# A change to a kernel

A Trainium2 kernel in Tile. Each change is traced through the code before it is run; then its result is given, and at the end why.

## The inputs

From the reference program:

~~~python
kernel_name = 'mk_gnn_resnorm_d4_gnn_r32_69cb88'
~~~

The reference program's inputs, by name, type and shape:

~~~text
x: float32 [3125, 128]
src: int32 [103125]
dst: int32 [103125]
edge_weight: float32 [103125]
L0_gnn_weight: float32 [128, 128]
L0_gnn_b: float32 [128]
L1_gnn_W: float32 [128, 128]
L1_gnn_att_src: float32 [4, 32]
L1_gnn_att_dst: float32 [4, 32]
L1_gnn_gat_bias: float32 [128]
L1_gnn_skip_W: float32 [128, 128]
L1_gnn_skip_b: float32 [128]
L1_gnn_ln_g: float32 [128]
L1_gnn_ln_b: float32 [128]
L2_gnn_Wq: float32 [128, 128]
L2_gnn_Wk: float32 [128, 128]
L2_gnn_Wv: float32 [128, 128]
L2_gnn_Wo: float32 [128, 128]
L3_gnn_w1_l: float32 [128, 256]
L3_gnn_w1_r: float32 [128, 256]
L3_gnn_b1: float32 [256]
L3_gnn_w2_l: float32 [256, 128]
L3_gnn_w2_r: float32 [256, 128]
L3_gnn_b2: float32 [128]
~~~

## The kernel

This version passes the check below. Parts that the changes do not touch are left out, as marked.

~~~python
from contextlib import ExitStack, contextmanager, nullcontext
import concourse.bass as bass
from concourse import mybir
from concourse.masks import make_identity
from concourse._compat import with_exitstack
F32 = mybir.dt.float32
BF16 = mybir.dt.bfloat16
F16 = mybir.dt.float16
F32R = mybir.dt.float32r
I32 = mybir.dt.int32
AF = mybir.ActivationFunctionType
OP = mybir.AluOpType
AX = mybir.AxisListType
PSUM = bass.MemoryType.PSUM
P = 128
N = 3125
NB = 25
NP = NB * P
# ... lines 19 to 28 left out
H, C = 4, 32
# ... lines 30 to 34 left out
):
    nc = tc.nc
    cst = ctx.enter_context(tc.tile_pool(name="cst", bufs=1))
# ... lines 38 to 41 left out
    ident = cst.tile([P, P], F32, name="ident")
    make_identity(nc, ident)
# ... lines 44 to 59 left out
    with ExitStack() as st:
# ... lines 61 to 87 left out
        nc.vector.tensor_tensor(
            away, spare[:, None, :].to_broadcast([P, KC // G, G]),
# ... lines 90 to 106 left out
        for s, a in enumerate((l1_as, l1_ad)):
            for h in range(H):
                nc.scalar.dma_start(att[h * C : (h + 1) * C, s, h : h + 1], a[h, :].rearrange("(c o) -> c o", o=1))
# ... lines 110 to 120 left out
        for s in range(KC // G):
            kr = kps.tile([P, G * P], F32, name="kr")
            wr_ps = kps.tile([P, G * P], F32, name="wr_ps")
            for q in range(G):
                c = s * G + q
                cols = slice(q * P, (q + 1) * P)
                nc.tensor.transpose(kr[:, cols], key[:, c : c + 1].to_broadcast([P, P]), ident)
                nc.tensor.transpose(wr_ps[:, cols], w_f[:, c : c + 1].to_broadcast([P, P]), ident)
# ... lines 129 to 149 left out
            for q in range(G):
# ... lines 151 to 154 left out
                for e in adds:
                    tc.declare_no_dep(d.ins, e.ins, reason="rows differ within a group")
# ... lines 157 to 165 left out
    def transposed(ps, o, i):
        for b0, n in GB:
            t = ps.tile([P, 512], F32, name="tr")
            for k in range(n):
                nc.tensor.transpose(t[:, k * P : (k + 1) * P], i[:, b0 + k, :], ident)
            copy(o[:, b0 * P : (b0 + n) * P], t[:, : n * P])
    def added_back(ps, o, i, plus):
        for b0, n in GB:
            t = ps.tile([P, 512], F32, name="tr")
            for k in range(n):
                nc.tensor.transpose(t[:, k * P : (k + 1) * P], i[:, (b0 + k) * P : (b0 + k + 1) * P], ident)
# ... lines 177 to 191 left out
    def layer_norm(o, i):
        with tc.tile_pool(name="ln", bufs=1) as lp:
# ... lines 194 to 205 left out
    with ExitStack() as st:
        fp = st.enter_context(tc.tile_pool(name="fp0", bufs=1))
        cp = st.enter_context(tc.tile_pool(name="cp0", bufs=2))
# ... lines 209 to 214 left out
        rows = table[0 : NP * NP, :].rearrange("(i p j) t -> i p (j t)", p=P, j=NP)
        for i in range(NB):
            cw = cp.tile([P, NP, 2], F32, name="cw")
            after_all(nc.sync.dma_start(cw.rearrange("p j t -> p (j t)"), rows[i]), adds)
            for k, (c, n) in enumerate(CH):
                nc.tensor.matmul(acc[:, k, :n], nm[:, i, :], cw[:, c : c + n, 1], start=(i == 0), stop=(i == NB - 1))
            cc = cp.tile([P, NP], F32, name="cc")
            nc.scalar.activation(cc, cw[:, :, 0], AF.Copy, accum_out=deg[:, i : i + 1])
# ... lines 223 to 228 left out
    with ExitStack() as st:
# ... lines 230 to 232 left out
        with tc.tile_pool(name="fp1", bufs=1) as fp, tc.tile_pool(name="ps1", bufs=4, space=PSUM) as ps:
# ... lines 234 to 241 left out
            nc.vector.tensor_tensor(r, r, both[:, None, :].to_broadcast([P, NB, P]), OP.add)
            wide = fp.tile([P, H, P], F32, name="wide")
            for h in range(H):
                nc.vector.tensor_copy(wide[:, h, :], att[:, 0, h : h + 1].to_broadcast([P, P]))
# ... lines 246 to 250 left out
        cp = st.enter_context(tc.tile_pool(name="cp1", bufs=2))
# ... lines 252 to 254 left out
        def counts(i):
            cc = cp.tile([P, NP], F32, name="cc")
            nc.sync.dma_start(cc, cd[i])
            own = cc[:, i * P : (i + 1) * P]
            nc.vector.tensor_tensor(own, own, ident, OP.add)
            no = cp.tile([P, NP], BF16, name="no")
# ... lines 261 to 263 left out
        def weights(i, h, cc, no, z):
            t = cp.tile([P, NP], F32, name="t")
# ... lines 266 to 272 left out
            e = cp.tile([P, NP], F32, name="e")
# ... lines 274 to 278 left out
        def gather(h, e, acc):
            for b0, n in GB:
                tr = ps.tile([P, 512], F32, name="tr")
                for k in range(n):
                    nc.tensor.transpose(tr[:, k * P : (k + 1) * P], e[:, (b0 + k) * P : (b0 + k + 1) * P], ident)
                eT = sp.tile([P, 512], F32, name="eT", bufs=4)
                nc.scalar.copy(eT[:, : n * P], tr[:, : n * P])
                for k in range(n):
                    b = b0 + k
                    nc.tensor.matmul(
                        acc[h * C : (h + 1) * C, :P], nm[:, b, h * C : (h + 1) * C], eT[:, k * P : (k + 1) * P],
                        start=(b == 0), stop=(b == NB - 1),
                    )
        def finish(i, z, acc):
# ... lines 293 to 295 left out
            nc.tensor.transpose(tr[:, :P], aT, ident)
            nc.vector.tensor_scalar(z, z, 1e-16, None, OP.add)
            nc.vector.reciprocal(z, z)
            for h in range(H):
                o = r[:, i, h * C : (h + 1) * C]
                nc.vector.scalar_tensor_tensor(o, tr[:, h * C : (h + 1) * C], z[:, h : h + 1], o, OP.mult, OP.add)
# ... lines 302 to 315 left out
    nc.vector.tensor_tensor(r, r, g_row[:, None, :].to_broadcast([P, NB, P]), OP.mult)
    nc.vector.tensor_tensor(r, r, b_row[:, None, :].to_broadcast([P, NB, P]), OP.add)
# ... lines 318 to 320 left out
    with ExitStack() as st:
# ... lines 322 to 324 left out
        with tc.tile_pool(name="fp2", bufs=1) as fp, tc.tile_pool(name="ps2", bufs=4, space=PSUM) as ps:
# ... lines 326 to 332 left out
        cp = st.enter_context(tc.tile_pool(name="cp2", bufs=2))
# ... lines 334 to 337 left out
        for i in range(NB):
            cc = cp.tile([P, NP], F32, name="cc")
            nc.sync.dma_start(cc, cd[i])
            no = cp.tile([P, NP], BF16, name="no")
            nc.gpsimd.tensor_scalar(no, cc, 0.0, -BIG, OP.is_equal, OP.mult)
            t = cp.tile([P, NP], F32, name="t")
# ... lines 344 to 359 left out
            ct = cp.tile([P, NB, P], F32, name="ct")
            for b0, n in GB:
                tr = ps.tile([P, 512], F32, name="tr")
                for k in range(n):
                    nc.tensor.transpose(tr[:, k * P : (k + 1) * P], cc[:, (b0 + k) * P : (b0 + k + 1) * P], ident)
                copy(ct[:, b0 : b0 + n, :].rearrange("p b d -> p (b d)"), tr[:, : n * P])
            nc.sync.dma_start(ctd[:, :, i * P : (i + 1) * P].rearrange("b p d -> p b d"), ct)
            for b0, n in GB:
                tr = ps.tile([P, 512], F32, name="tr")
                for k in range(n):
                    nc.tensor.transpose(tr[:, k * P : (k + 1) * P], t[:, (b0 + k) * P : (b0 + k + 1) * P], ident)
# ... lines 371 to 378 left out
    with ExitStack() as st:
        fp = st.enter_context(tc.tile_pool(name="fp3", bufs=1))
        cp = st.enter_context(tc.tile_pool(name="cp3", bufs=3))
# ... lines 382 to 387 left out
        for b0, n in GB:
            t = ps.tile([P, 512], F32, name="tr")
            for k in range(n):
                nc.tensor.transpose(t[:, k * P : (k + 1) * P], rdeg[:, b0 + k : b0 + k + 1].to_broadcast([P, P]), ident)
            copy(rdr[:, b0 * P : (b0 + n) * P], t[:, : n * P])
        def mean(o, i):
            acc = ap.tile([P, len(CH), 512], F32, name="acc")
            for b in range(NB):
                ct = cp.tile([P, NP], F32, name="ct")
                nc.sync.dma_start(ct, ctd[b])
                for k, (c, n) in enumerate(CH):
                    nc.tensor.matmul(acc[:, k, :n], i[:, b, :], ct[:, c : c + n], start=(b == 0), stop=(b == NB - 1))
            for k, (c, n) in enumerate(CH):
                nc.vector.tensor_tensor(o[:, c : c + n], acc[:, k, :n], rdr[:, c : c + n], OP.mult)
        xT = fp.tile([P, NP], F32, name="xT")
        transposed(ps, xT, x)
        aT = fp.tile([P, NP], F32, name="aT")
        mean(aT, x)
        uT = fp.tile([P, 2, NP], F32, name="uT")
        for f in range(2):
            for c, n in CH:
                t = ps.tile([P, 512], F32, name="tr")
                nc.tensor.matmul(t[:, :n], w1l[:, f * P : (f + 1) * P], aT[:, c : c + n], start=True, stop=False)
                nc.tensor.matmul(t[:, :n], w1r[:, f * P : (f + 1) * P], xT[:, c : c + n], start=False, stop=True)
                nc.scalar.activation(uT[:, f, c : c + n], t[:, :n], AF.Relu, bias=b1[:, f : f + 1])
        for b0, n in GB:
            t = ps.tile([P, 512], F32, name="tr")
            for k in range(n):
                for f in range(2):
                    nc.tensor.matmul(
                        t[:, k * P : (k + 1) * P], uT[:, f, (b0 + k) * P : (b0 + k + 1) * P], w2l[:, f, :],
                        start=(f == 0), stop=(f == 1),
                    )
            copy(nm[:, b0 : b0 + n, :].rearrange("p b d -> p (b d)"), t[:, : n * P])
        vT = fp.tile([P, NP], F32, name="vT")
        for c, n in CH:
            t = ps.tile([P, 512], F32, name="tr")
            for f in range(2):
                nc.tensor.matmul(t[:, :n], w2r[:, f, :], uT[:, f, c : c + n], start=(f == 0), stop=(f == 1))
            copy(vT[:, c : c + n], t[:, :n])
        mean(aT, nm)
        nc.vector.tensor_tensor(aT, aT, vT, OP.add)
        nc.scalar.activation(aT, aT, AF.Sigmoid, bias=b2)
        added_back(ps, r, aT, x)
    layer_norm(x, r)
    nc.sync.dma_start(out[0 : NF * P, :].rearrange("(b p) d -> p b d", p=P), x[:, 0:NF, :])
    nc.sync.dma_start(out[NF * P : N, :], x[0:NR, NF, :])
ER = 816
EW = 256
WN = 5
NW = 640
NG = 5
BW = 16
KW = WN * NB
NBT = NW // BW
# ... lines 443 to 449 stand in the diff
UP = 2.0**60
WS = 2.0**15
GM = 40.0
IG = [(0, 12), (12, 13)]
QG = [(0, 12), (12, 13)]
GN = 13
LN = N - (NB - 1) * P
GT = [(0, 4), (4, 4), (8, 4), (12, 4), (16, 4), (20, 2), (22, 2), (24, 1)]
NE = N + 1
CN = [(c, min(512, NE - c)) for c in range(0, NE, 512)]
CW = NE - 3 * 512
SN = [[(0, 512), (512, 512), (1024, 512)], [(0, 398), (398, 398), (796, 398), (1194, 395)]]
@with_exitstack
def fast_path(
    ctx, tc, flag, x_in, src, dst, ew, l0_w, l0_b, l1_w, l1_as, l1_ad, l1_gb, l1_sw, l1_sb, l1_g, l1_b,
    l2_wq, l2_wk, l2_wv, l2_wo, l3_w1l, l3_w1r, l3_b1, l3_w2l, l3_w2r, l3_b2, out,
):
    nc = tc.nc
    cst = ctx.enter_context(tc.tile_pool(name="f_cst", bufs=1))
    dram = ctx.enter_context(tc.tile_pool(name="f_dram", bufs=1, space=bass.MemoryType.DRAM))
    ctd = dram.tile([NB, P, NP], BF16, name="f_ctd")
    wd = dram.tile([NP, NP], F32, name="wd")
    ident = cst.tile([P, P], F32, name="f_ident")
    ident_b = cst.tile([P, P], BF16, name="ident_b")
    ones = cst.tile([P, P], F32, name="ones")
    nc.vector.memset(ones, 1.0)
    x = cst.tile([P, NB, P], F32, name="f_x")
    deg = cst.tile([P, NB], F32, name="f_deg")
    good = cst.tile([P, 5], F32, name="good")
    whole = cst.tile([P, 4], F32, name="whole")
    m_all = cst.tile([P, 1], F32, name="m_all")
    nc.vector.memset(m_all, 0.0)
    rr = [0]
    def copy(o, i):
        rr[0] ^= 1
        if rr[0]:
            nc.scalar.copy(o, i)
        else:
            nc.vector.tensor_copy(o, i)
    def load(name, ap, shape):
        t = cst.tile(shape, F32, name=name)
        with tc.issue_after(x_load.ins):
            nc.sync.dma_start(t, ap)
        return t
    def row(name, v, n):
# ... lines 495 to 507 left out
    zps = zero.enter_context(tc.tile_pool(name="f_zps", bufs=1, space=PSUM))
# ... lines 509 to 514 left out
    cps = three.enter_context(tc.tile_pool(name="f_cps", bufs=3, space=PSUM))
# ... lines 516 to 519 left out
    with ExitStack() as st:
# ... lines 521 to 533 left out
        make_identity(nc, ident)
# ... lines 535 to 548 left out
        prep.append(nc.vector.tensor_copy(diff[:, 0:1], ident[:, 0:1]))
        prep.append(nc.vector.tensor_tensor(diff[:, 1:], ident[:, 1:], ident[:, 0 : P - 1], OP.subtract))
# ... lines 551 to 554 left out
        prep.append(nc.vector.tensor_copy(ident_b, ident))
# ... lines 556 to 565 left out
        dk = zps.tile([P, RR + 1], F32, name="dk", tag="acc0")
# ... lines 567 to 573 left out
        def first_rows(g0, g1):
# ... lines 575 to 578 left out
            g = slice(g0, g1)
            nc.vector.tensor_tensor(
                less[:, g], wr[:, g, 0:RR], thr[:, g, None].to_broadcast([P, n, RR]), OP.is_lt
# ... lines 582 to 616 left out
    def keys_of(kid, kic, wei):
        k_ = ep.tile([P, 4, P], BF16, name="k_")
        w_ = ep.tile([P, 2, P], F32, name="w_", bufs=2)
        t = cps.tile([P, 4, P], F32, name="t", tag="cw")
        for h in range(2):
            nc.tensor.transpose(t[:, h, :], kid[:, h * P : (h + 1) * P], ident)
            last = nc.tensor.transpose(t[:, 2 + h, :], kic[:, h * P : (h + 1) * P], ident)
        nc.scalar.copy(k_, t)
        t = cps.tile([P, 4, P], F32, name="t", tag="cw")
        for h in range(2):
            with tc.issue_after(last.ins):
                tip["t"] = nc.tensor.transpose(t[:, h, :], wei[:, h * P : (h + 1) * P], ident)
        nc.scalar.activation(w_, t[:, 0:2, :], AF.Copy, scale=WS)
        return k_, w_
    def each(i, h):
        return i[:, h, :].rearrange("p (b w) -> p b w", w=BW)
    def pairs(i, h):
        return each(i, h)[:, :, :, None].to_broadcast([P, P // BW, BW, 2])
    def spread_keys(k_, w_):
        kd2 = kp.tile([P, P // BW, 2, BW, 2], BF16, name="kd2")
        kc2 = kp.tile([P, P // BW, 2, BW, 2], BF16, name="kc2")
        w2 = [kp.tile([P, P // BW, 2, BW, 2], F16, name=f"w2_{s}") for s in range(2)]
# ... lines 639 to 648 left out
    def second_parts(kd2, kc2, w2, wt):
        for h in range(2):
            tip["keys"] = nc.scalar.copy(w2[1][:, :, h, :, :], pairs(wt, h))
        return kd2, kc2, w2, wt
    tip = {}
    @contextmanager
    def behind(*names):
        with ExitStack() as st:
            for n in names:
                if n in tip:
                    st.enter_context(tc.issue_after(tip[n].ins))
            yield
# ... lines 661 to 676 left out
    for s, a in enumerate((l1_as, l1_ad)):
        for h in range(H):
            with tc.issue_after(x_load.ins):
                nc.sync.dma_start(att[h * C : (h + 1) * C, s * H + h : s * H + h + 1], a[h, :].rearrange("(c o) -> c o", o=1))
# ... lines 681 to 700 left out
    def products_of_weights():
        nc.gpsimd.tensor_tensor(both, gb_row, sb_row, OP.add)
        tw = {}
        for name, w in (("l1", l1_wt), ("q", wqt), ("k", wkt), ("v", wvt)):
            t = zps.tile([P, P], F32, name="trw", tag="acc3")
            nc.tensor.transpose(t, w, ident)
            tw[name] = ep.tile([P, P], F32, name="tw_" + name)
            nc.scalar.copy(tw[name], t)
        t = zps.tile([P, P], F32, name="trw", tag="acc3")
        nc.tensor.matmul(t[:, 0 : 2 * H], tw["l1"], att, start=True, stop=True)
        nc.scalar.copy(watt, t[:, 0 : 2 * H])
        t = zps.tile([P, P], F32, name="trw", tag="acc3")
        nc.tensor.matmul(t, tw["q"], tw["k"], start=True, stop=True)
        nc.scalar.copy(wyv[:, 0:P], t)
        t = zps.tile([P, P], F32, name="trw", tag="acc3")
        nc.tensor.matmul(t, tw["v"], wot, start=True, stop=True)
        nc.scalar.copy(wyv[:, P:], t)
    def xw_of(b0, n):
        t = zps.tile([P, 512], F32, name="trx", tag="acc0")
        for k in range(n):
            nc.tensor.transpose(t[:, k * P : (k + 1) * P], x[:, b0 + k, :], ident)
        xT = ep.tile([P, 512], F32, name="f_xTb")
        nc.scalar.copy(xT[:, : n * P], t[:, : n * P])
        t = zps.tile([P, 512], F32, name="trx", tag="acc2")
        for k in range(n):
            nc.tensor.matmul(t[:, k * P : (k + 1) * P], xT[:, k * P : (k + 1) * P], l0_wt, start=True, stop=True)
        nc.scalar.activation(
            xw[:, b0 : b0 + n, :].rearrange("p b d -> p (b d)"), t[:, : n * P], AF.Copy, scale=1.0 / WS
        )
    def layer_norm(lp, o, i, blocks, scalar=False):
        b0, n = blocks
        bs = lp.tile([P, n, 6], F32, name="bs")
        mv = lp.tile([P, n, 2], F32, name="mv")
        for b in range(n):
            nc.vector.bn_stats(bs[:, b, :], i[:, b0 + b, :])
        for b in range(n):
            nc.vector.bn_aggr(mv[:, b, :], bs[:, b, :])
        sd = lp.tile([P, n], F32, name="sd")
        nc.vector.tensor_scalar(sd, mv[:, :, 1], EPS, None, OP.add)
        nc.scalar.activation(sd, sd, AF.Sqrt)
        nc.vector.reciprocal(sd, sd)
        if scalar:
            ms = lp.tile([P, n], F32, name="ms")
            nc.vector.scalar_tensor_tensor(ms, mv[:, :, 0], -1.0, sd, OP.mult, OP.mult)
            for b in range(n):
                nc.scalar.activation(
                    o[:, b0 + b, :], i[:, b0 + b, :], AF.Identity, bias=ms[:, b : b + 1], scale=sd[:, b : b + 1]
                )
# ... lines 749 to 758 stand in the diff
                cw.rearrange("p c d -> p (c d)"), wd[i * P : (i + 1) * P, (b0 + h) * P : (b0 + h + m) * P]
            )
            for j in range(h, h + m):
                steps.append(lambda j=j, a=cw[:, j - h, :]: nc.tensor.matmul(
                    accs[j // 4][:, j % 4, :], a, xw[:, i, :], start=(i == 0 and j % 4 == 0),
                    stop=(i == NB - 1 and (j % 4 == 3 or j == n - 1)), skip_group_check=True,
                ))
        return steps
    def add0(*args):
        for f in adds0(*args):
            f()
    def end0(acc, b0, n):
        i = x[:, b0 : b0 + n, :]
        added = nc.vector.scalar_tensor_tensor(i, acc[:, 0:n, :], 0.0, i, OP.max, OP.add)
        layer_norm(lp0, i, i, (0, n), True)
        return added
    zp = front.enter_context(tc.tile_pool(name="f_zp", bufs=4))
    sp = front.enter_context(tc.tile_pool(name="f_stg", bufs=2))
    SB = 4
    wv_ = wd.rearrange("(w i) (c d) -> w (i c) d", i=WN, d=P)
    def make(b):
        if 1 <= b % 8 <= 4 and b < NBT - 8:
            with behind(0, "ws"):
                if b % 8 == 1:
                    keys[b // 8 + 1] = columns_of(b // 8 + 1)
                else:
                    keys[b // 8 + 1] = (keys_of, lambda *k: rests(*spread_keys(*k)), second_parts)[b % 8 - 2](*keys[b // 8 + 1])
        kd2, kc2, w2, wl = keys[b // 8]
        ohd = op_.tile([P, 2 * BW, P], F16, name="ohd")
        ohc = ohcs[b % 2]
# ... lines 789 to 797 stand in the diff
        both_ = [(ohd, kd2, P // 2), (ohc, kc2, (KW + 1) // 2)]
        for o, k, a in both_[:: 1 if b else -1]:
            for ww in some(0):
                made_ = nc.vector.tensor_tensor(
                    packed(o, ww)[:, :, 0:a], twos(k)[:, ww, 0:a],
                    ramp.rearrange("p (a t) -> p a t", t=2)[:, None, 0:a, :].to_broadcast(
                        [P, ww.stop - ww.start, a, 2]
                    ),
                    OP.is_equal,
                )
        if b == 0:
            with tc.issue_after(made_.ins):
                keys[0] = second_parts(*rests(kd2, kc2, w2, wl))
            kd2, kc2, w2, wl = keys[0]
        wod = []
        for s in range(2):
            f = of_.tile([P, 2 * BW, P], F16, name="wod")
            for ww in some(s):
                tip[s] = nc.vector.tensor_tensor(packed(f, ww), packed(ohd, ww), twos(w2[s])[:, ww], OP.mult)
# ... lines 817 to 823 stand in the diff
    ohcs = [ep.tile([P, 2 * BW, P], F16, name=f"ohc{k}") for k in range(2)]
    for o in ohcs:
        nc.gpsimd.memset(o[:, :, KW + 1 : P], 0.0)
    kept = []
    def store_counts(cs, i0, n, c=slice(0, NB)):
        nc.sync.dma_start(ctd[c, :, i0 : i0 + n].rearrange("c d i -> d c i"), cs[:, c, 0:n])
    cs = None
    acc0 = None
    done = 0
    extra = []
    todo = []
    order = None
    cur = make(0)
    for b in range(NBT):
        ohd, ohc, wod, more = cur
        cur = make(b + 1) if b + 1 < NBT else None
        nw = BW if b < NBT - 1 else LW
        if b % SB == 0:
            cs = sp.tile([P, NB, SB * BW * WN], BF16, name="cs")
            if b + SB == NBT:
                nc.gpsimd.memset(cs[:, :, ((SB - 1) * BW + LW) * WN :], 0.0)
        ws = sp.tile([P, BW, P], F32, name="ws", bufs=3)
        for k in range(0, nw, 4):
            cp = cps.tile([P, 4, P], F32, name="cp", tag="cw")
            wp = cps.tile([P, 4, P], F32, name="wp", tag="cw")
            for j in range(4):
                for q in range(2):
                    w = q * BW + k + j
                    nc.tensor.matmul(
                        cp[:, j, 0:KW], ohd[:, w, :], ohc[:, w, 0:KW], start=(j == 0 and q == 0), stop=(j == 3 and q == 1),
                        skip_group_check=True,
                    )
            for j in range(4):
                for q in range(2):
                    w = q * BW + k + j
                    for s in range(2):
                        tip["made"] = made = nc.tensor.matmul(
                            wp[:, j, :], ohc[:, w, :], wod[s][:, w, :], start=(j == 0 and q == 0 and s == 0),
                            stop=(j == 3 and q == 1 and s == 1), skip_group_check=True,
                        )
            i0 = (b % SB) * BW * WN + k * WN
            acts(
                nc.scalar.copy, cs[:, :, i0 : i0 + 4 * WN].rearrange("p c (w i) -> p c w i", i=WN),
                cp[:, :, 0:KW].rearrange("p w (i c) -> p c w i", c=NB),
            )
            if k % 8 == 4 and kept:
                store_counts(*kept.pop(0))
            more(k)
            tip["ws"] = acts(nc.scalar.copy, ws[0:KW, k : k + 4, :], wp[0:KW])
            if order:
                m = min(3, len(todo)) if b > 3 else 0
                for f in todo[:m]:
                    f()
                del todo[:m]
                if len(todo) <= 20 and (done + 1) * P <= b * BW * WN:
                    todo += adds0(zp, done, acc0, (0, Z0))
                    done += 1
        for a, e in ((0, 112), (112, KW)):
            nc.sync.dma_start(wv_[b * BW : b * BW + nw, a:e, :].rearrange("w k d -> k w d"), ws[a:e, 0:nw, :])
        if b == NBT - 1:
            for i in range(0, ZA, 3):
                held = of_.tile([P, 2 * 8, P], F32, name="wod")
                for j in range(3):
                    a = held[:, j * (NB - Z0) : (j + 1) * (NB - Z0), :]
                    nc.sync.dma_start(
                        a.rearrange("p c d -> p (c d)"), wd[(i + j) * P : (i + j + 1) * P, Z0 * P : NB * P]
                    )
                    extra += [(i + j, k, a[:, k, :]) for k in range(NB - Z0)]
        if b % SB == SB - 1 and b < NBT - 1:
            kept += [(cs, (b - SB + 1) * BW * WN, SB * BW * WN, slice(c, c + 5)) for c in range(0, NB, 5)]
        if b < 2:
            with behind("t", "keys"):
                for blocks in GB[4 * b : 4 * b + 4]:
                    xw_of(*blocks)
            if b == 1:
                nc.scalar.dma_start(xw[P - 1 : P, NB - 1, :], l0_b.rearrange("(o k) -> o k", o=1))
        if b == 2:
            with tc.issue_after(made.ins):
                products_of_weights()
            acc0 = [zps.tile([P, 4, P], F32, name=f"acc{k}", tag=f"acc{k}") for k in range(Z0 // 4)]
            order = ExitStack()
            order.enter_context(tc.manual_schedule(engines={mybir.EngineType.PE, mybir.EngineType.SP}))
    three.close()
    zpp = zero.enter_context(tc.tile_pool(name="f_zpp", bufs=1, space=PSUM))
    left = GB[Z0 // 4 :]
    acc1 = [zpp.tile([P, 4, P], F32, name=f"left{k}") for k in range(len(left))]
# ... lines 910 to 918 stand in the diff
                acc1[j // 4][:, j % 4, :], a, xw[:, i, :], start=(i == 0 and j % 4 == 0), stop=False, skip_group_check=True
            )
# ... lines 921 to 927 stand in the diff
    front.close()
    r = xw
    def turned(ps, xT, b0, n, tag="tr"):
        t = ps.tile([P, 512], F32, name="tr", tag=tag)
        for k in range(n):
            nc.tensor.transpose(t[:, k * P : (k + 1) * P], x[:, b0 + k, :], ident)
        copy(xT[:, b0 * P : (b0 + n) * P], t[:, : n * P])
    lp = ctx.enter_context(tc.tile_pool(name="f_p12", bufs=1))
    xT = lp.tile([P, NP], F32, name="f_xT")
    self_ = lp.tile([P, NB, H, C + 1], F32, name="self_")
    vo = self_.rearrange("p b h c -> p b (h c)")
    nq = lp.tile([P, NB], F32, name="nq")
    nm = lp.tile([P, len(QG)], F32, name="f_nm")
    due = []
    now = [0]
    lag = [1]
    spare = []
    ends = []
    def later(k, f):
        due.append((now[0] + k, f))
    def step():
        todo = [f for k, f in due if k <= now[0]]
        due[:] = [(k, f) for k, f in due if k > now[0]]
        for f in todo:
            f()
        now[0] += 1
    def bank():
# ... lines 955 to 961 stand in the diff
        return d
    def spread(d, n, o):
        t = bank()
        nc.tensor.matmul(t[:, 0:n], ones, d, start=True, stop=True)
        nc.vector.tensor_copy(o, t[:, 0:n])
    def most(sp, v, n, then):
        t = bank()
        nc.tensor.transpose(t[0:n, 0:P], v, ident)
        def seen():
            nc.vector.tensor_reduce(m_all[0:n, :], t[0:n, 0:P], AX.X, OP.max)
            d = sp.tile([P, 2 * H], F32, name="d_all")[:, 0:n]
            nc.vector.tensor_scalar(d, ident[:, 0:n], m_all[:, 0:1], None, OP.mult)
            later(1, lambda: widely(d))
        def widely(d):
            t = bank()
            nc.tensor.matmul(t[:, 0:n], ones, d, start=True, stop=True)
            later(lag[0], lambda: then(t[:, 0:n]))
        later(lag[0], seen)
    def moments1(sp, i, i0, n):
        bs = sp.tile([P, 13, 6], F32, name="bs1")[:, 0:n]
        mv = sp.tile([P, 13, 2], F32, name="mv1")[:, 0:n]
        for b in range(n):
            nc.vector.bn_stats(bs[:, b, :], i[:, i0 + b, :])
        for b in range(n):
            nc.vector.bn_aggr(mv[:, b, :], bs[:, b, :])
        sd = sp.tile([P, 13], F32, name="sd1")[:, 0:n]
        nc.vector.tensor_scalar(sd, mv[:, :, 1], EPS, None, OP.add)
        return mv, sd
    def norm1(sp, i, i0, n):
        mv, sd = moments1(sp, i, i0, n)
        nc.scalar.activation(sd, sd, AF.Sqrt)
        return sp, mv, sd
    def norm2(state, o, i, i0, n, on_v=False):
        sp, mv, sd = state
        nc.vector.reciprocal(sd, sd)
        if on_v:
            for b in range(n):
                nc.vector.tensor_scalar(
                    o[:, i0 + b, :], i[:, i0 + b, :], mv[:, b, 0:1], sd[:, b : b + 1], OP.subtract, OP.mult
                )
            return
        ms = sp.tile([P, 13], F32, name="ms1")[:, 0:n]
        nc.vector.scalar_tensor_tensor(ms, mv[:, :, 0], -1.0, sd, OP.mult, OP.mult)
        for b in range(n):
            nc.scalar.activation(
                o[:, i0 + b, :], i[:, i0 + b, :], AF.Identity, bias=ms[:, b : b + 1], scale=sd[:, b : b + 1]
            )
    def turn4(junk, b0, n):
        def one():
            t = bank()
            for k in range(n):
                nc.tensor.transpose(t[:, k * P : (k + 1) * P], x[:, b0 + k, :], ident)
# ... lines 1014 to 1069 left out
    def turns1(sp, i0, n, each):
        steps = []
        for b in range(0, n, 4):
            m = min(4, n - b)
            one, two = turn4(sp, i0 + b, m)
            steps.append(one)
            steps.append(lambda two=two: two(0))
            if m > 2:
                steps.append(lambda two=two: two(2))
        steps[0]()
        for k, f in enumerate(steps[1:]):
# ... lines 1081 to 1099 left out
    with ExitStack() as st:
        l1 = st.enter_context(tc.tile_pool(name="f_lp1", bufs=1))
# ... lines 1102 to 1105 left out
        fa = l1.tile([P, 2, NB, H], F32, name="fa")
# ... lines 1107 to 1112 left out
        F1 = C + 1
# ... lines 1114 to 1116 left out
        cp = st.enter_context(tc.tile_pool(name="f_cp1", bufs=8))
        mp = st.enter_context(tc.tile_pool(name="f_mp1", bufs=6))
        dp = st.enter_context(tc.tile_pool(name="f_dp1", bufs=2))
        for g in range(Z0 // 4):
            end0(acc0[g], *GB[g])
        def scores1(g):
            b0, n = GB[g]
            tag = f"acc{g if b0 < Z0 else 1}"
            turned(zps, xT, b0, n, tag)
            t, a = (t8, b0) if b0 < Z0 else (zps.tile([P, 512], F32, name="tr_s", tag="acc0"), 0)
# ... lines 1127 to 1129 left out
                    start=True, stop=True,
                )
            if b0 >= Z0:
                heads(t, b0, n)
            t = zps.tile([P, 512], F32, name="tr_ad", tag=tag)
            nc.tensor.matmul(t[0:H, : n * P], watt[:, H:], xT[:, b0 * P : (b0 + n) * P], start=True, stop=True)
            ad = fp.tile([H, 512], F32, name="ad", bufs=1)
            nc.scalar.copy(ad[:, : n * P], t[0:H, : n * P])
            nc.sync.dma_start(add_[:, b0 * P : (b0 + n) * P], ad[:, : n * P])
        def heads(t, b0, n):
            b = slice(b0, b0 + n)
            z = b0 * 2 * H if b0 < Z0 else 0
            nc.vector.tensor_copy(sa[:, b, :], t[:, z : z + n * 2 * H].rearrange("p (b h) -> p b h", h=2 * H))
            nc.vector.tensor_scalar(nas[:, b], sa[:, b, 0:H], -1.0, None, OP.mult)
            nc.gpsimd.tensor_scalar(bas[:, b], sa[:, b, 0:H], UP, None, OP.mult)
        def factors(b0, n):
            b = slice(b0, b0 + n)
            kb = km[:, None, :].to_broadcast([P, n, H])
            ta = fp.tile([P, NB, H], F32, name="ta", bufs=1)[:, 0:n]
            nc.vector.tensor_tensor(ta, sa[:, b, 0:H], kb, OP.subtract)
            u = fp.tile([P, NB, H], F32, name="u", bufs=1)[:, 0:n]
            nc.vector.tensor_tensor(u, sa[:, b, H:], kb, OP.add)
            e = fp.tile([P, 2, NB, H], F32, name="e", bufs=1)[:, :, 0:n]
            nc.vector.tensor_scalar(e[:, 0], u, 0.8, 0.0, OP.mult, OP.min)
            nc.vector.tensor_scalar(e[:, 1], u, -0.8, 0.0, OP.mult, OP.min)
            nc.scalar.activation(fa[:, 0, b], ta, AF.Exp)
            nc.scalar.activation(fa[:, 1, b], ta, AF.Exp, scale=0.2)
            nc.scalar.activation(own1[:, b], ta, AF.Exp, scale=-0.8)
            nc.scalar.activation(fb[:, :, b], e, AF.Exp)
            nc.vector.tensor_scalar(fa[:, 1, b], fa[:, 1, b], -1.0, None, OP.mult)
            nc.vector.tensor_tensor(own1[:, b], own1[:, b], fb[:, 1, b], OP.mult)
            nc.vector.tensor_tensor(own1[:, b], own1[:, b], fb[:, 0, b], OP.max)
            nc.gpsimd.tensor_tensor(self_[:, b, :, C], own1[:, b], fa[:, 0, b], OP.mult)
            split3(
                fp, lambda k: of_v(b, k).rearrange("p a (s c) -> p a s c", c=F1)[:, :, :, C],
                fa[:, :, b].rearrange("p s b h -> p (b h) s"), [P, n * H, 2], "fs", [P, 12 * H, 2],
            )
            v = vp[:, b].rearrange("p b h k c -> p (b h) k c")
            nc.vector.tensor_scalar(v[:, :, :, 2 * F1 + C], v[:, :, :, F1 + C], -1.0, None, OP.mult)
        def of_v(b, k):
            return vp[:, b].rearrange("p b h k c -> p (b h) k c")[:, :, k, 0 : 2 * F1]
        def values(b):
            n = min(2, NB - b)
            t = zps.tile([P, 2, P], F32, name="trw2", tag=f"acc{b // 2 % 2}")
            for k in range(n):
                nc.tensor.matmul(t[:, k, :], xT[:, (b + k) * P : (b + k + 1) * P], l1_wt, start=True, stop=True)
# ... lines 1176 to 1185 stand in the diff
            split3(
                fp, lambda k: of_v(b, k).rearrange("p a (s c) -> p a s c", c=F1)[:, :, :, 0:C],
                v.rearrange("p b h s c -> p (b h) s c"), [P, n * H, 2, C], "vs", [P, 2 * H, 2, C],
            )
            v = vp[:, b].rearrange("p b h k c -> p (b h) k c")
            nc.vector.tensor_scalar(v[:, :, :, 2 * F1 : 2 * F1 + C], v[:, :, :, F1 : F1 + C], -1.0, None, OP.mult)
        items = [(g, h, c) for g in range(len(IG)) for h in range(H) for c in range(NB)]
        adrs = {}
        ready_ = {}
        pins = {}
        summed = []
        def behind_sum(c):
            if summed and 2 <= c <= 5:
                return tc.issue_after(summed[-1].ins)
            return ExitStack()
        def masks(g, h, c):
            i0, n = IG[g]
            if c == 0:
                adr = dp.tile([P, GN * P], F32, name="adr")
                nc.sync.dma_start(
                    adr[:, : n * P],
                    bass.AP(tensor=add_.tensor, offset=add_.offset + h * NP + i0 * P, ap=[[0, P], [1, n * P]]),
                )
                adrs[g, h] = adr
            ct = cp.tile([P, GN * P], BF16, name="ct1")
            nc.sync.dma_start(ct[:, : n * P], ctd[c, :, i0 * P : (i0 + n) * P])
            m = mp.tile([P, GN * P], BF16, name="cm")
            if c % 5 == 4 and (h == 0 or c == 14):
                with behind_sum(c):
                    pins["v"] = nc.vector.scalar_tensor_tensor(
                        m[:, : n * P], adrs[g, h][:, : n * P], nas[:, c, h : h + 1], ct[:, : n * P], OP.is_gt, OP.mult
                    )
            else:
                pins["a"] = nc.scalar.activation(
                    m[:, : n * P], adrs[g, h][:, : n * P], AF.Relu, bias=bas[:, c, h : h + 1], scale=UP
                )
                with behind_sum(c):
                    pins["v"] = nc.vector.tensor_tensor(m[:, : n * P], m[:, : n * P], ct[:, : n * P], OP.min)
            whole = not (h > 0 and c % 5 == 1)
            if not whole:
                pins["v"] = nc.vector.tensor_tensor(ct[:, : n * P], ct[:, : n * P], m[:, : n * P], OP.subtract)
            ready_[g, h, c] = (ct, m, whole)
        spare.append(lambda: zps.tile([P, 512], F32, name="few", tag="acc1"))
        keep = {}
        def top():
            heads(t8, 0, 8)
            ex = fp.tile([P, H], F32, name="ex", bufs=1)
            nc.vector.tensor_reduce(ex, sa[:, 0:8, 0:H].rearrange("p b h -> p h b"), AX.X, OP.max)
            keep["d"] = highest(fp, ex, H)
        def more_values():
            nonlocal ready
            values(ready)
            ready += 2
        ready = 0
        marks = {ZA - 1: lambda: [scores1(g) for g in range(2)], ZA: top}
        marks[ZA + 1] = lambda: (spread(keep["d"], H, km), factors(0, 8))
        marks[ZA + 2] = lambda: (more_values(), scores1(2))
        marks[ZA + 3] = more_values
        marks[ZA + 4] = lambda: scores1(3)
        marks[ZA + 5] = more_values
# ... lines 1246 to 1256 stand in the diff
                masks(*items[(i - 19) // 2])
        sp = st.enter_context(tc.tile_pool(name="f_sp1", bufs=2))
        later(3, lambda: scores1(Z0 // 4))
        later(5, lambda: scores1(Z0 // 4 + 1))
        later(7, lambda: factors(Z0, NB - Z0))
        for g, (b0, n) in enumerate(left):
            added = end0(acc1[g], b0, n)
        def in_range():
            ex = fp.tile([P, 2 * H], F32, name="ex2", bufs=1)
            nc.vector.tensor_reduce(ex[:, 0:H], sa[:, :, 0:H].rearrange("p b h -> p h b"), AX.X, OP.max)
            nc.vector.tensor_reduce(ex[:, H:], nas.rearrange("p b h -> p h b"), AX.X, OP.max)
            def rest(t):
                ka = fp.tile([P, 2 * H], F32, name="ka", bufs=1)
                nc.vector.tensor_copy(ka, t)
                nc.vector.tensor_tensor(ka[:, 0:H], ka[:, 0:H], km, OP.subtract)
                nc.vector.tensor_scalar(ka[:, 0:H], ka[:, 0:H], 2.0, None, OP.mult)
                nc.vector.tensor_tensor(ka[:, H:], ka[:, H:], km, OP.add)
                sm = fp.tile([P, 1], F32, name="sm", bufs=1)
                nc.vector.tensor_reduce(sm, ka, AX.X, OP.max)
                nc.vector.tensor_scalar(good[:, 0:1], sm, GA, None, OP.is_le)
            later(1, lambda: most(fp, ex, 2 * H, rest))
        def products(acc, g, h, c, k):
            ct, m, whole = ready_[g, h, c]
            def out_(a, z):
                return acc[k // 2][:, k % 2 * HW : (k % 2 + 1) * HW].rearrange("p (s c) -> p s c", s=3)[:, :, a:z]
            w = PW if h == 0 else 2 * F1
            z = 2 * F1 if whole else F1
            nc.tensor.matmul(
                out_(F1, w), ct[:, k * P : (k + 1) * P], vp[:, c, h, :, 2 * F1 : F1 + w],
                start=(c == 0 and k % 2 == 0), stop=False, skip_group_check=True,
            )
            pins["p"] = nc.tensor.matmul(
                out_(0, z), m[:, k * P : (k + 1) * P], vp[:, c, h, :, 0:z],
                start=False, stop=(c == NB - 1 and (k % 2 == 1 or k == IG[g][1] - 1)), skip_group_check=True,
            )
        def skips(b, last):
            n = min(4, last - b)
            t = bank()
            for k in range(n):
                nc.tensor.matmul(
                    t[:, k * P : (k + 1) * P], xT[:, (b + k) * P : (b + k + 1) * P], l1_swt, start=True, stop=True
                )
            later(lag[0], lambda: nc.vector.tensor_tensor(
                r[:, b : b + n, :], t[:, 0 : n * P].rearrange("p (b d) -> p b d", d=P),
                both[:, None, :].to_broadcast([P, n, P]), OP.add,
# ... lines 1302 to 1304 left out
        def sums(acc, g, h):
# ... lines 1306 to 1319 left out
            fbb = [fb[:, s, i0 : i0 + n, h, None].to_broadcast([P, n, F1]) for s in range(2)]
# ... lines 1321 to 1326 left out
            def quotients():
                rz = pool.tile([P, GN], F32, name="rz")[:, 0:n]
                nc.vector.tensor_scalar(rz, hi[:, :, C], 1e-38, None, OP.max)
                nc.vector.reciprocal(rz, rz)
                nc.gpsimd.tensor_tensor(
                    hi[:, :, 0:C], hi[:, :, 0:C], rz[:, :, None].to_broadcast([P, n, C]), OP.mult
                )
                rh = r[:, i0 : i0 + n, h * C : (h + 1) * C]
                nc.gpsimd.tensor_tensor(rh, rh, hi[:, :, 0:C], OP.add)
# ... lines 1336 to 1354 left out
        for x_, (g, h, c) in enumerate(items):
            i0, n = IG[g]
            if c == 0:
                acc = [zps.tile([P, 512], F32, name="acc1", tag=f"acc{k}") for k in ((3, 4, 2), (0, 3, 4, 2))[g]]
                acc += [zpp.tile([P, 512], F32, name="acc1", tag=k) for k in ("tr_sa", "left0", "left1")]
            if (g, h, c) == (0, 1, 0):
                lag[0] = 4
            if (g, h, c) in ((0, 1, 0), (0, 3, 0)):
                later(0, lambda of=IG[h // 2]: skips(of[0], sum(of)))
            if (g, h, c) == (0, 2, 12):
                later(0, in_range)
            if x_ % 5 == 4 and 2 <= x_ // 10 <= 9:
                b = (x_ - 24) // 5 * 2
                if b < NB:
                    xs = x[:, b : min(b + 2, NB), :]
                    nc.gpsimd.tensor_tensor(xs, xs, b_row[:, None, :].to_broadcast([P, xs.shape[1], P]), OP.add)
            with ExitStack() as behind:
                if x_ >= NB:
                    for i in pins.values():
                        behind.enter_context(tc.issue_after(i.ins))
# ... lines 1375 to 1407 left out
    class Banks:
        def __init__(self, names):
            self.names, self.used = names, {}
        def tile(self, shape, d, name, tag=None):
            tag = tag or name
            of = self.names[tag]
            k = self.used[tag] = self.used.get(tag, -1) + 1
            return pool8.tile(shape, d, name=name, tag=f"bank{of[k % len(of)]}")
# ... lines 1416 to 1450 left out
    with ExitStack() as st:
        l2 = st.enter_context(tc.tile_pool(name="f_lp2", bufs=1))
        yT = l2.tile([P, NP], F32, name="yT")
        cp = st.enter_context(tc.tile_pool(name="f_cp2", bufs=3))
# ... lines 1455 to 1462 left out
        def degrees():
# ... lines 1464 to 1467 left out
            nc.tensor.transpose(t[0:NB, 0:P], rdeg, ident)
# ... lines 1469 to 1501 left out
        def scores(q, c):
            i0, n = QG[q]
            w = min(n * P, N - i0 * P)
            ct = cp.tile([P, 13 * P], BF16, name="ct2")
            nc.sync.dma_start(ct[:, :w], ctd[c, :, i0 * P : i0 * P + w])
            e = cp.tile([P, 13 * P], F32, name="e2")
# ... lines 1508 to 1545 left out
        for x_, (q, c) in enumerate(items):
# ... lines 1547 to 1572 left out
            elif c == NB - 1:
# ... lines 1574 to 1578 left out
                for k0 in range(0, n, 3):
                    m = min(3, n - k0)
                    t = acc[k0 // 3][:, 0 : m * (P + 1)].rearrange("p (b d) -> p b d", d=P + 1)
                    z = cp.tile([P, 3], F32, name="z2")
# ... lines 1583 to 1598 left out
    with ExitStack() as st:
# ... lines 1600 to 1610 left out
        def add1(ct, b, k):
            for s in range(2):
                done = nc.tensor.matmul(
# ... lines 1614 to 1616 left out
            return done
        for b in range(NB - HB):
            for h in range(2):
                ct = early[b, h] if b < 2 else widened(*loaded(half3(b, h)))
                for k in ((0, 1, 2), (3, 4, 5, 6))[h]:
                    a = CN[k][0] - h * CN[3][0]
                    done = add1(ct[:, a : a + CN[k][1]], b, k)
            if 3 <= b < 17 and b % 2:
                with tc.issue_after(done.ins):
# ... lines 1626 to 1692 left out
        def turned_back(c, n):
# ... lines 1694 to 1696 left out
            for j in range(m):
                w = min(P, n - j * P)
                nc.tensor.transpose(t[0:w, j, :], sg[c][:, j * P : j * P + w], ident)
# ... lines 1700 to 1741 left out
        def finish3(banks, on_v=False):
            b0 = banks[0][1] // P
            m = sum((n + P - 1) // P for _, _, n in banks)
# ... lines 1745 to 1772 left out
        after = iter(())
# ... lines 1774 to 1779 left out
        after = finish3(first)
# ... lines 1781 to 1789 left out
        after = finish3(then, True)
# ... lines 1791 to 1844 left out
def kernel(**inputs):
# ... lines 1846 to 1851 left out
    for name in _INS:
        a = _np.ascontiguousarray(inputs[name])
        arrays[f"in_{name}_dram"] = a
        args.append(nc.dram_tensor(f"in_{name}_dram", a.shape, mybir.dt.from_np(a.dtype), kind="ExternalInput").ap())
    for i, (shape, dtype) in enumerate(_OUTS):
        dt = mybir.dt.from_np(_np.dtype(dtype))
        args.append(nc.dram_tensor(f"out_{i}_dram", shape, dt, kind="ExternalOutput").ap())
# ... lines 1859 to 1862 left out
~~~

## The check

Each version is built for the chip and then run in the instruction-level simulator with its race detector on. The run must end, and the outputs must be finite and agree with the reference within bounds. A version can fail by a data race, a semaphore race, a deadlock, NaN or inf, wrong values, a read of memory that it has not written, or a refusal by the build. The simulator fills memory that was never written with NaN and refuses most reads of bytes that still belong to an earlier tile. Tile gives a tile its slot at its first write; tiles of one tag take their slots in the order in which the code first writes them, while other ready work may be reordered; a deadlock over slots is found when the kernel is built.

## Change 1, to the kernel above

~~~diff
--- before.py
+++ after.py
@@ -443,7 +443,7 @@
 LW = 4
 AW = 10
 NL = (NBT - 1) * BW + LW
-ZA = 6
+ZA = 3
 Z0 = 20
 V1 = 100
 GA = 80.0
@@ -749,10 +749,10 @@
             return
         for b in range(n):
             nc.vector.tensor_scalar(o[:, b0 + b, :], i[:, b0 + b, :], mv[:, b, 0:1], sd[:, b : b + 1], OP.subtract, OP.mult)
-    def adds0(pool, i, accs, blocks, tag="cw"):
+    def adds0(pool, i, accs, blocks, tag="cw", of=(0, 10)):
         b0, n = blocks
         steps = []
-        for h in range(0, n, 10):
+        for h in [h for h in of if h < n]:
             m = min(10, n - h)
             cw = pool.tile([P, min(10, n), P], F32, name="cw", tag=tag)[:, 0:m]
             nc.sync.dma_start(
@@ -789,9 +789,10 @@
         def twos(k):
             k = k[:, b % 8, :, :, :].rearrange("p q w t -> p (q w) t")
             return k[:, :, None, :].to_broadcast([P, 2 * BW, P // 2, 2])
+        aw = AW if b > 2 else AW + 4
         def some(s):
             if b < NBT - 1:
-                return [slice(0, 2 * BW if s == 0 else 2 * BW - AW)]
+                return [slice(0, 2 * BW if s == 0 else 2 * BW - aw)]
             return [slice(0, LW), slice(BW, BW + LW)]
         def packed(o, ww):
             return o[:, ww].rearrange("p w (a t) -> p w a t", t=2)
@@ -817,7 +818,8 @@
             wod.append(f)
         def more(k):
             if b < NBT - 1:
-                for w in range(BW - AW + (0, 4, 7, AW)[k // 4], BW - AW + (4, 7, AW, AW)[k // 4]):
+                ends_ = (0, aw // 2 - 1, 3 * aw // 4, aw, aw)
+                for w in range(BW - aw + ends_[k // 4], BW - aw + ends_[k // 4 + 1]):
                     at = (b % 8) * BW + w
                     acts(nc.scalar.activation, wod[1][:, BW + w, :], ohd[:, BW + w, :], AF.Copy, scale=wl[:, 1, at : at + 1])
         return ohd, ohc, wod, more
@@ -910,9 +912,12 @@
     t8 = zpp.tile([P, 512], F32, name="tr_sa")
     for f in todo:
         f()
-    rows = [adds0(zp, i, acc0, (0, Z0)) for i in range(done, NB)]
-    for f in sum(rows[:-2], []):
+    for f in sum([adds0(zp, i, acc0, (0, Z0)) for i in range(done, NB - 2)], []):
         f()
+    rows = [[], []]
+    for h in (0, 10):
+        for k in range(2):
+            rows[k] += adds0(zp, NB - 2 + k, acc0, (0, Z0), of=(h,))
     def adds1(some):
         for i, j, a in some:
             nc.tensor.matmul(
@@ -921,7 +926,7 @@
     adds1(extra)
     store_counts(cs, (NBT - SB) * BW * WN, SB * BW * WN)
     for k in range(0, Z0, 4):
-        for steps in rows[-2:]:
+        for steps in rows:
             for f in steps[k : k + 4]:
                 f()
     order.close()
@@ -955,7 +960,7 @@
         return spare[-1]()
     def highest(sp, v, n):
         t = bank()
-        nc.tensor.transpose(t[0:n, 0:P], v, ident)
+        tip["few"] = nc.tensor.transpose(t[0:n, 0:P], v, ident)
         nc.vector.tensor_reduce(m_all[0:n, :], t[0:n, 0:P], AX.X, OP.max)
         d = sp.tile([P, 2 * H], F32, name="d_all")[:, 0:n]
         nc.vector.tensor_scalar(d, ident[:, 0:n], m_all[:, 0:1], None, OP.mult)
@@ -1176,10 +1181,11 @@
             h_ = t[:, 0:n].rearrange("p b (h c) -> p b h c", c=C)
             b = slice(b, b + n)
             v = fp.tile([P, 2, H, 2, C], F32, name="v")[:, 0:n]
-            for s in range(2):
-                nc.vector.tensor_tensor(
-                    v[:, :, :, s, :], h_, fa[:, s, b, :, None].to_broadcast([P, n, H, C]), OP.mult
-                )
+            nc.vector.tensor_tensor(
+                v.rearrange("p b h s c -> p (b h) s c"),
+                h_.rearrange("p b h c -> p (b h) c")[:, :, None, :].to_broadcast([P, n * H, 2, C]),
+                fa[:, :, b].rearrange("p s b h -> p (b h) s")[:, :, :, None].to_broadcast([P, n * H, 2, C]), OP.mult,
+            )
             nc.gpsimd.tensor_tensor(
                 self_[:, b, :, 0:C], v[:, :, :, 0, :], own1[:, b, :, None].to_broadcast([P, n, H, C]), OP.mult,
             )
@@ -1246,11 +1252,12 @@
         marks[ZA + 6] = lambda: scores1(4)
         marks[ZA + 7] = lambda: (more_values(), heads(t8, 8, Z0 - 8))
         marks[ZA + 8] = lambda: factors(8, Z0 - 8)
-        for i in (15, 17, 20, 22):
+        for i in (12, 14, 16, 18, 20, 22):
             marks[i] = more_values
         for i in range(NB):
             if i >= ZA:
-                add0(cp, i, acc1, (Z0, NB - Z0), "ct1")
+                with behind(*("few",)[: i > ZA + 1]):
+                    add0(cp, i, acc1, (Z0, NB - Z0), "ct1")
             if i in marks:
                 marks[i]()
             if i in (19, 21, 23):
~~~

### Trace

1. Hunks, in order.
 - `ZA = 3`: sets the number of `wd` rows held in `held` tiles (tag `wod`), the start of `add0` in the late loop, and the `marks` positions.
 - `adds0(..., of=(0, 10))`: the column chunks become a parameter. It touches `cw` tiles and the `accs` banks.
 - `aw = AW if b > 2 else AW + 4` and `some`: set the range of `wod[1]` that the Vector engine fills.
 - `ends_` in `more`: sets the range of `wod[1]` that the Scalar engine fills.
 - `rows`: tiles of rows 23 and 24 come in another order, tag `cw` of `f_zp`, 4 slots.
 - `for steps in rows`: follows from that.
 - `tip["few"]`: records the transpose in `highest`.
 - `values`: one multiply replaces two, with `v`, `h_` (PSUM) and `fa`.
 - `marks` at 12, 14, ..., 22, and `behind(*("few",)[: i > ZA + 1])` around `add0`.

2. `ZA = 3`. `for i in range(0, ZA, 3)` now runs once, with i = 0. It fills 15 of the 16 blocks of one `held` tile and lists rows 0, 1 and 2 in `extra`. `adds1(extra)` starts `acc1[0]` at (i=0, j=0) and `acc1[1]` at (i=0, j=4). The late loop then adds rows 3 to 24 with `start` false, since `i == 0` fails there. Every row is added exactly once, and `stop` falls on row 24. The accumulation into `acc1` is complete.

3. `adds0` with `of`. For n = 20 the list is [0, 10] with m = 10 each. For n = 5 the list is [0] with m = 5. For `of=(10,)` it is [10], and j runs 10 to 19 with `cw[:, j - h, :]` at 0 to 9. The default calls behave as before.

4. Do the reordered `rows` block on slots? The tiles come as (23, h0), (24, h0), (23, h10), (24, h10). Each DMA waits at most for matmuls of rows up to 22, which stand earlier on the PE queue. The four tiles fit four slots at once. `rows[0]` has 20 steps, j = 0 to 19, and the slices `steps[k : k + 4]` for k = 0 to 16 use each once. No wait points forwards.

5. `wod[1]` division. For b > 2, `aw = 10`. `some(1)` gives `slice(0, 22)`, and `ends_ = (0, 4, 7, 10, 10)`, which are the old numbers. `more(0)` writes BW + 6 to BW + 9, `more(4)` writes BW + 10 to BW + 12, and `more(8)` writes BW + 13 to BW + 15. For b = 0, 1, 2, `aw = 14`: `some(1)` gives `slice(0, 18)`, so the Vector engine writes indices 0 to 17. `ends_ = (0, 6, 10, 14, 14)`. `more(0)` writes w = 2 to 7, indices 18 to 23. `more(4)` writes indices 24 to 27, and `more(8)` writes 28 to 31. The union is 0 to 31, so by coverage alone nothing is missing.

6. Is each index written before it is read? In the main loop the order within one k is: the `cp` matmuls, the `wp` matmuls reading `wod[s][:, w, :]` with `w = q * BW + k + j`, the copy to `cs`, and only then `more(k)`. With `aw = 10`, k = 0 and q = 1 read 16 to 19, all below 22. At k = 4 the reads are 20 to 23, where 22 and 23 come from `more(0)`. At k = 8 the reads are 24 to 27: 24 and 25 from `more(0)`, 26 and 27 from `more(4)`. At k = 12 the reads are 28 to 31: 28 from `more(4)`, 29 to 31 from `more(8)`. The old division was in time everywhere.

7. The same with `aw = 14` at b = 0. At k = 0, q = 1, s = 1, the matmuls with j = 0 and 1 read 16 and 17, written by the Vector multiply. Those with j = 2 and 3 read `wod[1][:, 18, :]` and `wod[1][:, 19, :]`. Their only writer is `more(0)`, which comes after these matmuls in the code. `more` belongs to the current b, since `ohd, ohc, wod, more = cur` precedes `cur = make(b + 1)`, so no earlier call fills them. `make` is printed from `aw` through its return, apart from nothing between the `tip[s]` multiply and `wod.append(f)`; no other write of `f` stands there. Dependencies follow program order, so Tile sees a later write after a read and makes `more(0)` wait for the matmul. The matmul therefore reads two blocks of a fresh tile that nothing has written. It repeats for b = 1 and 2.

8. Could the read be harmless? At b = 0 the tile `wod` of s = 1 is new in `of_`; blocks 18 and 19 hold never-written bytes, or those of an earlier pool's tile. `wod[1]` is the moving operand against `ohc[:, w, :]`, so a NaN there spreads to the sums in `wp[:, 2:4, :]`, then through `ws` to `wd`. Zeros in the one-hot `ohc` do not mask a NaN.

9. Remaining places: the `marks`. `more_values` runs at i = 5, 6, 8, 10 for blocks 0 to 7, after `factors(0, 8)` at 4. `factors(8, 12)` is at 11, and the calls at 12 to 22 handle blocks 8 to 19. `scores1(4)` at 9 has made `xT` up to block 19. After the loop `ready` is 20 rather than 16; the code that goes on from it is left out.

10. `behind(*("few",)[: i > ZA + 1])`. It is empty for i ≤ 4 and holds "few" from i = 5. `top` at i = 3 calls `highest`, which sets `tip["few"]`. That transpose depends on `heads(t8, 0, 8)` and tag `acc1` tiles of groups 0 and 1, none of which needs `add0` of rows 5 and later. No cycle forms. The later `as behind` rebinding comes after this loop.

11. The merged multiply in `values`. The shapes are all [P, 8, 2, 32] for n = 2. `h_` has step 0 over s, and `fa` has steps 1, NB * H and 0. Only one input lies in PSUM, and three free dims are also used by the passing `is_equal` with `twos(k)`. The values equal the former two products.

12. Weighing. The one fault is in steps 7 and 8: at b = 0, k = 0 the `wp` matmuls read blocks 18 and 19 of `wod[1]` before `more(0)` writes them, on every schedule. The forecast is a read of unwritten tile memory, met early in the run. NaN in `wd` would be its consequence if the read itself were not reported.

Verdict before the run: it reads memory that it has not written, or goes out of bounds (chance of passing: 4 in 100).

### Result

The version read memory that it had not written, or went out of bounds.

~~~text
RuntimeError: Attempt to read data for sbuf tensor wod_336 (id: 84) accessed memory that's uninitialized
~~~

## Trying a fix

Step 7 found it: the `wod_336` of the message is a `wod[1]` whose blocks 18 and 19 are read at k = 0 before `more(0)` fills them. `AW + 4` set this off. The Vector multiply must cover blocks 0 to 19, so `aw` may be at most 12.

~~~diff
--- before.py
+++ after.py
@@ -790,5 +790,5 @@
             k = k[:, b % 8, :, :, :].rearrange("p q w t -> p (q w) t")
             return k[:, :, None, :].to_broadcast([P, 2 * BW, P // 2, 2])
-        aw = AW if b > 2 else AW + 4
+        aw = AW if b > 2 else AW + 2
         def some(s):
             if b < NBT - 1:
~~~

With `aw = 12` the Vector engine fills 0 to 19, and `ends_` is (0, 5, 9, 12, 12). Then `more(0)` fills 20 to 24, `more(4)` 25 to 28 and `more(8)` 29 to 31, each before its reads at k = 4, 8 and 12. The larger share for the Scalar engine stays in the first three rounds. What remains is a second fault hidden behind the first, likely in the code left out that goes on from `ready = 20`. Chance of passing: 85 in 100.

The patched version passed the check.

The run confirms that filling `wod[1]` up to index 19 up front closes the fault; the patched version was not run on a chip. It cures the fault and adds no order. It gives up two of the four extra blocks per early iteration that the change moved to the Scalar engine. The try's "must cover" is too strict: a `more` piece issued before the k = 0 matmuls could fill 18 and 19 and keep `AW + 4`.

## Why change 1 failed

Within an iteration the `wp` matmuls for k stand before `more(k)`, so what k = 0 reads has to be written before the loop over k. With q = 1 that reaches index `BW + 3`, and as the code stands the up-front slice has to end at `BW + 4` or later. Before the change, `AW` = 10 put its end at 22. A chip would be harmed too (not run): by the code the matmuls take whatever bytes the slot holds, and those enter the sums bound for `wd`.

The trace in hindsight. Step 7 decided it, and step 6 supplied the order of matmuls and `more(k)`. Recounted, one detail is false and does not touch the fault: step 10 speaks of tag `acc1` tiles of groups 0 and 1, but `tag = f"acc{g if b0 < Z0 else 1}"` gives group 0 `acc0`. The result settles the question of step 8 in favour of never-written bytes; the NaN path into `wd` was not reached. The patched version keeps the same `ends_` formula, and its pass bears out the coverage reasoning of step 5 for `aw` = 10 and the try's for 12; it does not exercise the division with `aw` = 14. Step 9 stopped at left-out code for what follows `ready` = 20; the pass of the patched version answers that in the simulator. The second fault that the try spoke of did not show.

To carry over. When a tile's filling is divided between an up-front engine pass and pieces issued inside the consuming loop, check for each trip that the up-front part, together with the pieces issued before that trip's reads, covers everything the trip reads, and do so separately for each value the division point can take. Full coverage of the tile by the end is not enough.
